# A change to a kernel

A Trainium2 kernel in Tile. Each change is traced through the code before it is run; then its result is given, and at the end why.

## The inputs

The reference program's inputs, by name, type and shape:

~~~text
x: float32 [4, 512, 512]
ctx_2048: float32 [4, 512, 512]
mask_Bx1xS2_ff0: float32 [4, 1, 512]
L0_attn_W_in: float32 [512, 1536]
L0_attn_b_in: float32 [1536]
L0_attn_W_out: float32 [512, 512]
L0_attn_b_out: float32 [512]
L0_attn_gamma: float32 [512]
L0_attn_beta: float32 [512]
L0_ffn_W_q: float32 [512, 128]
L0_ffn_keys: float32 [2, 64, 64]
L0_ffn_down_embed: float32 [1024, 512]
L0_ffn_up_embed: float32 [1024, 512]
L0_ffn_gate_w: float32 [512, 2048]
L0_ffn_up_w: float32 [512, 2048]
L0_ffn_down_w: float32 [2048, 512]
~~~

## The kernel

This version passes the check below.

~~~python
from contextlib import ExitStack
import numpy as np
import concourse.bass as bass
import concourse.tile as tile
from concourse import mybir
from concourse.masks import make_identity
from concourse._compat import with_exitstack
F32 = mybir.dt.float32
FPR = mybir.dt.float32r
BF = mybir.dt.bfloat16
I32 = mybir.dt.int32
U32 = mybir.dt.uint32
AF = mybir.ActivationFunctionType
ALU = mybir.AluOpType
AX = mybir.AxisListType
TC = dict(schedule_with_timeline_sim=True)
B, S, D = 4, 512, 512
P = 128
NT = S // P
KC = D // P
FF = 2048
NPAIR = FF // 256
NKEY = 64
TOPK = 8
NEXP = 1024
LN_EPS = 1e-5
FP8_MAX = 448.0
BUD = 2.4
NG = 8
ET = mybir.EngineType
ORDER1 = {ET.PE}
ORDER2 = {ET.PE}
def f32(ap):
    return ap.bitcast(F32)
@with_exitstack
def kernel_body(
    ctx: ExitStack,
    tc: tile.TileContext,
    x: bass.AP,
    ctx_in: bass.AP,
    mask: bass.AP,
    w_in: bass.AP,
    b_in: bass.AP,
    w_out: bass.AP,
    b_out: bass.AP,
    gamma: bass.AP,
    beta: bass.AP,
    w_q: bass.AP,
    keys: bass.AP,
    table: bass.AP,
    gate_w: bass.AP,
    up_w: bass.AP,
    down_w: bass.AP,
    trig: bass.AP,
    out: bass.AP,
):
    nc = tc.nc
    ve, sc, gp, pe = nc.vector, nc.scalar, nc.gpsimd, nc.tensor
    def pool(name, bufs, **kw):
        return ctx.enter_context(tc.tile_pool(name=name, bufs=bufs, **kw))
    const = pool("const", 1)
    xp = pool("xp", 1)
    wm = pool("wm", 12)
    ot = pool("ot", 10)
    raw = pool("raw", 3)
    xtp = pool("xtp", 4)
    xh = pool("xh", 4)
    vp = pool("vp", 2)
    yq = pool("yq", 2)
    qb = pool("qb", 2)
    qt = pool("qt", 1)
    yt = pool("yt", 8)
    bm = pool("bm", 1)
    sm = pool("sm", 3)
    psA = pool("psA", 4, space=bass.MemoryType.PSUM)
    psB = pool("psB", 2, space=bass.MemoryType.PSUM)
    psC = pool("psC", 2, space=bass.MemoryType.PSUM)
    cnt = [0]
    def T(pl, shape, dt=F32, tag="t"):
        cnt[0] += 1
        import sys
        fr = sys._getframe(1)
        if fr.f_code.co_name in ("acc",):
            fr = fr.f_back
        loc = fr.f_locals
        lab = fr.f_code.co_name + "".join(f"_{k}{loc[k]}" for k in ("b", "p", "t", "f", "c", "kc", "pr") if isinstance(loc.get(k), int))
        return pl.tile(shape, dt, tag=tag, name=f"{lab}_{tag}{cnt[0]}")
    def acc(pl):
        return T(pl, [P, 512])
    X = [[T(xp, [P, D], F32, f"x{b}_{t}") for t in range(NT)] for b in range(B)]
    def load_x(b):
        for t in range(NT):
            nc.sync.dma_start(X[b][t], x[b, t * P : (t + 1) * P, :])
    w_in_r = w_in.rearrange("(k p) f -> p k f", p=P)
    w_out_r = w_out.rearrange("(h k p) f -> h p k f", h=2, p=P)
    def split(dst_hi, dst_lo, src, lo_eng):
        h = sc.copy(dst_hi, src)
        lo_eng.tensor_tensor(dst_lo, src, f32(dst_hi), ALU.subtract)
        return h
    load_x(0)
    in_raw = {}
    def load_in(c):
        r = T(ot, [P, KC, 256])
        nc.sync.dma_start(r, w_in_r[:, :, c * 256 : (c + 1) * 256])
        in_raw[c] = r
    load_in(2)
    gcol = T(const, [P, KC], F32, "gcol")
    bcol = T(const, [P, KC], F32, "bcol")
    qcol = T(const, [P, 12], F32, "qcol")
    with nc.allow_non_contiguous_dma(reason="small columns"):
        nc.scalar.dma_start(gcol, gamma.rearrange("(k p) -> p k", p=P))
        nc.scalar.dma_start(bcol, beta.rearrange("(k p) -> p k", p=P))
        nc.scalar.dma_start(qcol, b_in.rearrange("(k p) -> p k", p=P))
    load_in(3)
    load_in(4)
    load_in(5)
    load_x(1)
    trg = T(ot, [P, 2, S])
    nc.sync.dma_start(trg, trig.rearrange("p (c s) -> p c s", c=2))
    load_in(0)
    load_in(1)
    bo = T(bm, [P, D])
    nc.sync.dma_start(bo, b_out.rearrange("(o f) -> o f", o=1).broadcast_to([P, D]))
    wq = T(const, [P, KC, P], F32, "wq")
    nc.sync.dma_start(wq, w_q.rearrange("(k p) f -> p k f", p=P))
    keyT = T(const, [P, 2, NKEY], F32, "keyT")
    for h in range(2):
        nc.sync.dma_start(keyT[h * 64 : (h + 1) * 64], keys.rearrange("t d k -> d t k"))
    ident = T(const, [P, P], F32, "ident")
    make_identity(nc, ident)
    identb = T(const, [P, P], BF, "identb")
    gp.tensor_copy(identb, ident)
    mhalf = T(const, [P, 8], F32, "mhalf")
    gp.memset(mhalf, -0.5)
    ones = T(const, [P, P], F32, "ones")
    gp.memset(ones, 1.0)
    iota8 = T(const, [P, TOPK], F32, "iota8")
    for m in range(TOPK):
        gp.memset(iota8[:, m : m + 1], float(m))
    amx = T(const, [P, B * NT], F32, "amx")
    amc = T(const, [P, 2 * B], F32, "amc")
    sc_col = T(const, [P, 8], F32, "sccol")
    WI = {}
    def split_in(c, eng):
        h, l = T(wm, [P, KC, 256], FPR), T(wm, [P, KC, 256], FPR)
        split(h, l, in_raw[c], eng)
        WI[c] = (h, l)
    def w_in_chunk(c):
        h, l = WI[c // 2]
        cs = slice((c % 2) * P, (c % 2 + 1) * P)
        return [(h[:, k, cs], l[:, k, cs]) for k in range(KC)]
    oh, ol = [None] * KC, [None] * KC
    gates = {}
    def gate(inst, key):
        if key in gates:
            tc.add_manual_dep(
                getattr(inst, "ins", inst),
                gates[key],
                mybir.DependencyInfo(mybir.DependencyClass.NoSync, mybir.DependencyReason.DATA),
                reason="slots",
            )
    def mark(inst, key):
        gates[key] = getattr(inst, "ins", inst).name
    def load_wout():
        for h2 in range(2):
            r = T(raw, [P, 2, 512])
            nc.sync.dma_start(r, w_out_r[h2])
            h, l = T(ot, [P, 2, 512], FPR), T(ot, [P, 2, 512], FPR)
            gate(split(h, l, r, gp), "kv1")
            for j in range(2):
                oh[2 * h2 + j] = h[:, j, :]
                ol[2 * h2 + j] = l[:, j, :]
    def mm3(ps, triples, start=True, stop=True):
        n = len(triples)
        last = None
        for i, (lh, ll, rh, rl) in enumerate(triples):
            pe.matmul(ps, lh, rh, start=start and i == 0, stop=False)
            pe.matmul(ps, lh, rl, start=False, stop=False)
            last = pe.matmul(ps, ll, rh, start=False, stop=stop and i == n - 1)
        return last
    def stats(mv, src):
        st = T(sm, [P, 6], F32, "st")
        ve.bn_stats(st, src)
        ve.bn_aggr(mv, st)
    def rstd(rs, var, n):
        v = T(sm, [P, n], F32, f"vpe{n}")
        ve.tensor_scalar(v, var, LN_EPS, None, ALU.add)
        gp.tensor_tensor(rs, v, mhalf[:, 0:n], ALU.pow)
    LN = {}
    def ln_a(key, src):
        mv = T(sm, [P, 2], F32, "mv")
        stats(mv, src)
        rs = T(sm, [P, 1], F32, "rs")
        rstd(rs, mv[:, 1:2], 1)
        LN[key] = (mv, rs)
    def ln_b(key, dst, src):
        mv, rs = LN.pop(key)
        ve.tensor_scalar(dst, src, mv[:, 0:1], rs, ALU.subtract, ALU.mult)
    XTh, XTl = [None] * B, [None] * B
    ln_state = {}
    def ln1_a(b, ts):
        if b not in ln_state:
            ln_state[b] = (
                T(sm, [P, NT, 2], F32, "mv4"),
                T(sm, [P, NT], F32, "rs4"),
                [T(xh, [P, D]) for _ in range(NT)],
            )
        mv, rs, xn = ln_state[b]
        for t in ts:
            stats(mv[:, t, :], X[b][t])
        t0, n = ts[0], len(ts)
        rstd(rs[:, t0 : t0 + n], mv[:, t0 : t0 + n, 1], n)
    def ln1_b(b, ts):
        mv, rs, xn = ln_state[b]
        for t in ts:
            ve.tensor_scalar(
                xn[t], X[b][t], mv[:, t, 0:1], rs[:, t : t + 1], ALU.subtract, ALU.mult
            )
    def ln1_bias(b, t):
        gp.tensor_tensor(X[b][t], X[b][t], bo, ALU.add)
    def ln1_transpose(b, kc):
        if kc == 0:
            XTh[b], XTl[b] = T(xtp, [P, KC, S], FPR), T(xtp, [P, KC, S], FPR)
        xn = ln_state[b][2]
        ps = acc(psC)
        for t in range(NT):
            pe.transpose(ps[:, t * P : (t + 1) * P], xn[t][:, kc * P : (kc + 1) * P], ident)
        v = T(vp, [P, S])
        sc.activation(v, ps, AF.Identity, bias=bcol[:, kc : kc + 1], scale=gcol[:, kc : kc + 1])
        sc.copy(XTh[b][:, kc, :], v)
        ve.tensor_tensor(XTl[b][:, kc, :], v, f32(XTh[b][:, kc, :]), ALU.subtract)
    KV = {}
    def kv_chunk(b, w, c):
        ps = acc(psA)
        ch = 4 * (w + 1) + c
        wc = w_in_chunk(ch)
        last = mm3(
            ps, [(wc[k][0], wc[k][1], XTh[b][:, k, :], XTl[b][:, k, :]) for k in range(KC)]
        )
        if c % 2 == 0:
            KV[b, w, c // 2] = T(ot, [P, 2, S])
        bias = qcol[:, ch : ch + 1]
        last = sc.activation(KV[b, w, c // 2][:, c % 2, :], ps, AF.Identity, bias=bias)
        q = T(yt, [P, S])
        sc.activation(q, ps, AF.Square, bias=bias)
        if c == 0:
            KV[b, w] = q
        else:
            gp.tensor_tensor(KV[b, w], KV[b, w], q, ALU.add)
        return last
    Acol = {}
    CH = {}
    def chain_a(b):
        pss = acc(psC)
        for w in range(2):
            for t in range(NT):
                pe.matmul(
                    pss[:, w * NT + t : w * NT + t + 1],
                    KV[b, w][:, t * P : (t + 1) * P],
                    ones[:, 0:1],
                    start=True,
                    stop=True,
                )
        ss = T(sm, [P, 8], F32, "ss")
        ve.tensor_copy(ss, pss[:, 0:8])
        rr = T(sm, [P, 8], F32, "rr")
        gp.tensor_tensor(rr, ss, mhalf, ALU.pow)
        CH[b] = rr
    def chain_b(b):
        rr = CH[b]
        r4 = T(sm, [P, NT], F32, "r4")
        ve.tensor_tensor(r4, rr[:, 0:NT], rr[:, NT : 2 * NT], ALU.mult)
        dg = T(yq, [P, NT, P])
        ve.tensor_tensor(
            dg,
            ident.unsqueeze(1).broadcast_to([P, NT, P]),
            r4.unsqueeze(2).broadcast_to([P, NT, P]),
            ALU.mult,
        )
        psr = acc(psC)
        pe.matmul(psr, ones, dg.rearrange("p t c -> p (t c)"), start=True, stop=True)
        CH[b] = psr
    def chain_c(b):
        rb = CH[b].unsqueeze(1).broadcast_to([P, 2, S])
        K0, K2, V0, V2 = KV[b, 0, 0], KV[b, 0, 1], KV[b, 1, 0], KV[b, 1, 1]
        ve.tensor_tensor(K0, K0, rb, ALU.mult)
        xc = T(ot, [P, 2, S])
        gp.tensor_tensor(xc[:, 0, :], K0[:, 0, :], V0[:, 1, :], ALU.mult)
        gp.tensor_tensor(xc[:, 1, :], K0[:, 1, :], V0[:, 0, :], ALU.mult)
        gp.tensor_tensor(xc[:, 0, :], xc[:, 0, :], xc[:, 1, :], ALU.add)
        ve.tensor_tensor(K2, K2, rb, ALU.mult)
        CH[b] = (xc, T(sm, [P, 8], F32, "am"))
    def ttr(b, o, i0, i1, a):
        am = CH[b][1]
        ve.tensor_tensor_reduce(o, i0, i1, 1.0, 0.0, ALU.mult, ALU.add, am[:, a : a + 1])
    def chain_d(b):
        K0, K2, V2 = KV[b, 0, 0], KV[b, 0, 1], KV[b, 1, 1]
        for j in range(2):
            ttr(b, V2[:, j, :], K2[:, j, :], V2[:, j, :], 2 + j)
    def chain_e(b):
        xc, am = CH[b]
        K0, V0 = KV[b, 0, 0], KV[b, 1, 0]
        ttr(b, V0, K0, V0, 4)
        ve.tensor_tensor(V0[:, 0, :], V0[:, 0, :], V0[:, 1, :], ALU.subtract)
        ttr(b, V0[:, 0, :], V0[:, 0, :], trg[:, 0, :], 5)
        ttr(b, xc[:, 0, :], xc[:, 0, :], trg[:, 1, :], 6)
        ve.tensor_tensor(am[:, 5:6], am[:, 5:6], am[:, 6:7], ALU.subtract)
        ve.tensor_tensor(am[:, 0:1], am[:, 4:5], am[:, 5:6], ALU.add)
        ve.tensor_tensor(am[:, 1:2], am[:, 4:5], am[:, 5:6], ALU.subtract)
        ve.tensor_scalar(am[:, 0:2], am[:, 0:2], 0.25, 0.5, ALU.mult, ALU.add)
        ve.tensor_scalar(am[:, 2:4], am[:, 2:4], 0.5, 0.5, ALU.mult, ALU.add)
        Acol[b] = am
    YT = {}
    def q_chunk(b, c):
        ps = acc(psB)
        wc = w_in_chunk(c)
        mm3(ps, [(wc[k][0], wc[k][1], XTh[b][:, k, :], XTl[b][:, k, :]) for k in range(KC)])
        y = T(yq, [P, S])
        ve.tensor_scalar(y, ps, qcol[:, c : c + 1], Acol[b][:, c : c + 1], ALU.add, ALU.mult)
        h, l = T(yt, [P, S], FPR), T(yt, [P, S], FPR)
        sc.copy(h, y)
        i = gp.tensor_tensor(l, y, f32(h), ALU.subtract)
        YT.setdefault(b, []).append((h, l))
        return i
    OP = {}
    def out_mm(b, t, ks):
        if t not in OP:
            OP[t] = acc(psA)
        cs = slice(t * P, (t + 1) * P)
        mm3(
            OP[t],
            [(YT[b][k][0][:, cs], YT[b][k][1][:, cs], oh[k], ol[k]) for k in ks],
            start=ks[0] == 0,
            stop=ks[-1] == KC - 1,
        )
    def out_a(b, t):
        ps = OP.pop(t)
        xt = X[b][t]
        ve.scalar_tensor_tensor(xt, xt, 2.0, ps, ALU.mult, ALU.add)
        ln_a((b, t), xt)
    def out_b(b, t):
        xt = X[b][t]
        ln_b((b, t), xt, xt)
        ve.tensor_reduce(
            amx[:, b * NT + t : b * NT + t + 1], xt, AX.X, ALU.max, apply_absolute_value=True
        )
    GM = {}
    def gmax_a(src):
        m = T(sm, [P, 1], F32, "gm")
        ve.tensor_reduce(m, src, AX.X, ALU.max)
        ps = acc(psC)
        pe.transpose(ps[0:1, 0:P], m, ident)
        GM["p"] = ps
    def gmax_b():
        ps = GM["p"]
        m1 = T(sm, [1, 1], F32, "gm1")
        ve.tensor_reduce(m1, ps[0:1, 0:P], AX.X, ALU.max)
        ve.tensor_scalar(m1, m1, 1e-12, None, ALU.max)
        ve.reciprocal(m1, m1)
        ve.tensor_scalar(m1, m1, FP8_MAX, None, ALU.mult)
        ps2 = acc(psC)
        pe.matmul(ps2[:, 0:1], ones[0:1, :], m1, start=True, stop=True)
        GM["q"] = ps2
    def gmax_c(c):
        ve.tensor_copy(sc_col[:, c : c + 1], GM["q"][:, 0:1])
        ve.tensor_scalar(
            sc_col[:, c + 1 : c + 2], sc_col[:, c : c + 1], float(2.0**20), None, ALU.mult
        )
    def quantize(dst, src, col):
        y = T(yq, [P, 512])
        i = sc.activation(y, src, AF.Copy, scale=sc_col[:, col : col + 1])
        m = T(xh, [P, 512])
        sc.activation(m, y, AF.Copy, scale=float(2.0**20))
        mi = m.bitcast(I32)
        ve.tensor_scalar(mi, mi, 0x7F800000, 0x00400000, ALU.bitwise_and, ALU.bitwise_or)
        ve.scalar_tensor_tensor(y, m, 1.5 * 2.0**14, y, ALU.max, ALU.add)
        ve.scalar_tensor_tensor(dst, m, 1.5 * 2.0**14, y, ALU.max, ALU.subtract, reverse1=True)
        return i
    ctx_r = ctx_in.rearrange("b (k p) f -> b p k f", p=P)
    def ctx_amax(b, h):
        r = T(raw, [P, 2, 512])
        nc.sync.dma_start(r, ctx_r[b, :, 2 * h : 2 * h + 2, :])
        ve.tensor_reduce(
            amc[:, 2 * b + h : 2 * b + h + 1], r, AX.XY, ALU.max, apply_absolute_value=True
        )
    CQ = {}
    def ctx_quant(b, k):
        if k == 0:
            CQ[b] = T(raw if b == 0 else ot, [P, KC, 512], BF)
        if k % 2 == 0:
            CQ[b, "r"] = T(raw, [P, 2, 512])
            nc.sync.dma_start(CQ[b, "r"], ctx_r[b, :, k : k + 2, :])
        quantize(CQ[b][:, k, :], CQ[b, "r"][:, k % 2, :], 2)
    CT = {}
    def c_quant(b, t):
        xt = X[b][t]
        if t == 0:
            mk = T(bm, [P, D])
            nc.sync.dma_start(mk, mask[b].broadcast_to([P, D]))
            CQ[b, "m"] = mk
        q = T(qb, [P, D], BF)
        quantize(q, xt, 0)
        gp.tensor_tensor(xt, xt, CQ[b, "m"], ALU.add)
        CT[b, t] = q
    def c_tr(b, t):
        q = CT.pop((b, t))
        pst = T(psC, [P, KC, P], BF)
        for k in range(KC):
            pe.transpose(pst[:, k, :], q[:, k * P : (k + 1) * P], identb)
        qT = T(qt, [P, KC, P], BF)
        sc.copy(qT, pst)
        CT[b, t] = qT
    def c_mm(b, t, pool=None):
        xt = X[b][t]
        qT = CT.pop((b, t))
        ps = acc(pool or psC)
        for k in range(KC):
            pe.matmul(ps, qT[:, k, :], CQ[b][:, k, :], start=k == 0, stop=k == KC - 1)
        ve.scalar_tensor_tensor(xt, ps, sc_col[:, 4:5], xt, ALU.mult, ALU.add)
        ln_a((b, t), xt)
    def c_norm(b, t):
        ln_b((b, t), X[b][t], X[b][t])
    def x2_transpose(b, t, build, q, pool=None):
        src = X[b][t]
        ps = acc(pool or psC)
        for kc in range(KC):
            pe.transpose(ps[:, kc * P : (kc + 1) * P], src[:, kc * P : (kc + 1) * P], ident)
        psv = ps.rearrange("p (k c) -> p k c", k=KC)
        if build:
            if t == 0:
                XTh[b], XTl[b] = T(xtp, [P, KC, S], FPR), T(xtp, [P, KC, S], FPR)
            cs = slice(t * P, (t + 1) * P)
            hi = XTh[b][:, :, cs]
            sc.copy(hi, psv)
            ve.tensor_tensor(XTl[b][:, :, cs], psv, f32(hi), ALU.subtract)
        if q:
            xf = T(vp, [P, KC, P])
            sc.copy(xf, psv)
            CT[b, t] = xf
    Z = {}
    def query(b, t):
        xf = CT.pop((b, t))
        ps = acc(psC)
        for k in range(KC):
            pe.matmul(ps[:, 0:P], wq[:, k, :], xf[:, k, :], start=k == 0, stop=k == KC - 1)
        if t == 0:
            Z[b] = T(ot, [P, S, 2])
            gp.memset(Z[b], 0.0)
        for h in range(2):
            hs = slice(h * 64, (h + 1) * 64)
            sc.copy(Z[b][hs, t * P : (t + 1) * P, h], ps[hs, 0:P])
    gate_r = gate_w.rearrange("(k p) f -> p k f", p=P)
    up_r = up_w.rearrange("(k p) f -> p k f", p=P)
    down_r = down_w.rearrange("(f p) d -> p f d", p=P)
    WP = {}
    WR = {}
    def load_w(key, pr, w):
        fs = slice(pr * 256, (pr + 1) * 256)
        src = (gate_r[:, :, fs], up_r[:, :, fs], down_r[:, 2 * pr : 2 * pr + 2, :])[w]
        r = T(raw, [P] + [int(v) for v in src.shape[1:]])
        nc.sync.dma_start(r, src)
        WR[key, pr, w] = r
    def split_w(key, pr, w):
        r = WR.pop((key, pr, w))
        h, l = T(wm, list(r.shape), FPR), T(wm, list(r.shape), FPR)
        gate(split(h, l, r, gp), "kv3")
        WP[key, pr, w] = (h, l)
    ACCS = {}
    def mlp_mm(b, f, w):
        pr, j = f // 2, f % 2
        fs = slice(j * P, (j + 1) * P)
        h, l = WP[b, pr, w]
        ps = acc(psB)
        mm3(
            ps,
            [(h[:, k, fs], l[:, k, fs], XTh[b][:, k, :], XTl[b][:, k, :]) for k in range(KC)],
        )
        return ps
    def mlp_silu(psg):
        s = T(vp, [P, S])
        sc.activation(s, psg, AF.Silu)
        return s
    def mlp_h(s, psu):
        hh = T(yq, [P, S])
        ve.tensor_tensor(hh, s, psu, ALU.mult)
        h, l = T(yt, [P, S], FPR), T(yt, [P, S], FPR)
        sc.copy(h, hh)
        ve.tensor_tensor(l, hh, f32(h), ALU.subtract)
        return h, l
    def mlp_down(b, f, hl, ts):
        pr, j = f // 2, f % 2
        wh, wl = WP[b, pr, 2]
        if b not in ACCS:
            ACCS[b] = [acc(psA) for _ in range(NT)]
        for t in ts:
            cs = slice(t * P, (t + 1) * P)
            mm3(
                ACCS[b][t],
                [(hl[0][:, cs], hl[1][:, cs], wh[:, j, :], wl[:, j, :])],
                start=f == 0,
                stop=f == 2 * NPAIR - 1,
            )
    def final_add(b, t):
        ve.tensor_tensor(X[b][t], X[b][t], ACCS[b][t], ALU.add)
    def final_a(b, t):
        ln_a((b, t), X[b][t])
    def final_b(b, t):
        o = T(xh, [P, D])
        ln_b((b, t), o, X[b][t])
        nc.sync.dma_start(out[b, t * P : (t + 1) * P, :], o)
    R = {}
    def route_scores(tb):
        p, half = tb // 2, tb % 2
        blk = T(xh, [P, 512])
        ublk = blk.bitcast(U32)
        v8 = lambda tl, c: tl[:, c : c + 32].rearrange("p (a k) -> p a k", k=8)
        v16 = lambda tl, c: tl[:, c : c + 64].rearrange("p (a t k) -> p a t k", t=2, k=8)
        ps = acc(psC)
        for tt in range(NT):
            for t in range(2):
                z = Z[p + 2 * t].rearrange("p j h -> p (j h)")
                c = half * NT + tt
                pe.matmul(
                    ps[:, (tt * 2 + t) * 64 : (tt * 2 + t + 1) * 64],
                    z[:, c * P : (c + 1) * P],
                    keyT[:, t, :],
                    start=True,
                    stop=True,
                )
        s = T(vp, [P, NT, 2, 64])
        sc.copy(s, ps.rearrange("p (a t k) -> p a t k", a=4, t=2))
        R[tb] = dict(
            s=s,
            m8=v16(blk, 0),
            s8=v8(blk, 64),
            e=v8(blk, 96),
            uf=v8(blk, 128),
            xf=v8(blk, 160),
            sel=(v8(blk, 192), v8(blk, 224)),
            i8=v16(ublk, 256),
            pk=v8(ublk, 320),
            u=v8(ublk, 352),
        )
    def route_top(tb, tts):
        r = R[tb]
        for tt in tts:
            for t in range(2):
                ve.max(r["m8"][:, tt, t, :], r["s"][:, tt, t, :])
                ve.max_index(r["i8"][:, tt, t, :], r["m8"][:, tt, t, :], r["s"][:, tt, t, :])
    def route_topk(tb):
        r = R[tb]
        al = T(xh, [P, NT, 8, 8])
        for tt in range(NT):
            ve.tensor_tensor(
                al[:, tt],
                r["m8"][:, tt, 0, :].unsqueeze(2).broadcast_to([P, 8, 8]),
                r["m8"][:, tt, 1, :].unsqueeze(1).broadcast_to([P, 8, 8]),
                ALU.add,
            )
            flat = al[:, tt].rearrange("p a b -> p (a b)")
            ve.max(r["s8"][:, tt, :], flat)
            ve.max_index(r["pk"][:, tt, :], r["s8"][:, tt, :], flat)
        e = r["e"]
        ve.tensor_tensor(
            e, r["s8"], r["s8"][:, :, 0:1].broadcast_to([P, NT, 8]), ALU.subtract
        )
        sc.activation(e, e, AF.Exp)
    def route_pick(tb):
        r = R[tb]
        for t, (op, a) in enumerate(((ALU.logical_shift_right, 3), (ALU.bitwise_and, 7))):
            u, uf, xf, so = r["u"], r["uf"], r["xf"], r["sel"][t]
            ve.tensor_scalar(u, r["pk"], a, None, op)
            ve.tensor_copy(uf, u)
            ve.tensor_copy(xf, r["i8"][:, :, t, :])
            oh8 = T(xh, [P, NT, 8, 8])
            ve.tensor_tensor(
                oh8.rearrange("p a k m -> p (a k) m"),
                uf.rearrange("p a k -> p (a k)").unsqueeze(2).broadcast_to([P, 32, 8]),
                iota8.unsqueeze(1).broadcast_to([P, 32, 8]),
                ALU.is_equal,
            )
            ve.tensor_tensor(oh8, oh8, xf.unsqueeze(2).broadcast_to([P, NT, 8, 8]), ALU.mult)
            ve.tensor_reduce(so, oh8, AX.X, ALU.add)
    def route_finish(tb):
        r = R[tb]
        ix, e, near, far = r["uf"], r["e"], r["xf"], r["sel"][0]
        ve.scalar_tensor_tensor(ix, r["sel"][0], float(NKEY), r["sel"][1], ALU.mult, ALU.add)
        idx = T(const, [P, NT, 8], U32, f"idx_{tb}")
        ve.tensor_copy(idx, ix)
        ve.tensor_scalar(near, ix, float(NEXP - 1), None, ALU.is_lt)
        sm8 = T(sm, [P, NT], F32, "sm8")
        ve.tensor_reduce(sm8, e, AX.X, ALU.add)
        ve.reciprocal(sm8, sm8)
        w = T(const, [P, NT, 9], F32, f"w_{tb}")
        ve.tensor_tensor(e, e, sm8.unsqueeze(2).broadcast_to([P, NT, 8]), ALU.mult)
        ve.tensor_tensor(w[:, :, 0:8], e, near, ALU.mult)
        ve.tensor_tensor(far, e, w[:, :, 0:8], ALU.subtract)
        ve.tensor_reduce(w[:, :, 8:9], far, AX.X, ALU.add)
        R[tb] = (w, idx)
    EX = {}
    G = []
    LAST = {}
    def load_last():
        g = T(ot, [P, 2 * D])
        nc.sync.dma_start(g, table[NEXP - 1 : NEXP, :].broadcast_to([P, 2 * D]))
        LAST["g"] = g
    def make_gather():
        for i in range(NG):
            g = T(ot if i < 6 else wm, [P, 2 * D])
            gate(gp.memset(g, 0.0), "q3")
            G.append(g)
    GRP = [(0, 1), (2, 3), (4, 5), (6, 7, 8)]
    def expert_gather(b, t, gi):
        _, idx = R[b]
        for k in GRP[gi]:
            if k == 8:
                EX[b, t, 8] = LAST["g"]
                continue
            n = EX.get("n", 0)
            EX["n"] = n + 1
            g = G[n % NG]
            gp.indirect_dma_start(
                out=g,
                out_offset=None,
                in_=table,
                in_offset=bass.IndirectOffsetOnAxis(ap=idx[:, t, k : k + 1], axis=0),
                bounds_check=NEXP - 2,
                oob_is_err=False,
            )
            EX[b, t, k] = g
    def expert_dots(b, t, gi):
        dots = T(sm, [P, 3], F32, "dots")
        n = len(GRP[gi])
        for j, k in enumerate(GRP[gi]):
            g = EX[b, t, k]
            junk = T(vp, [P, D]) if k == 8 else g[:, 0:D]
            ve.tensor_tensor_reduce(
                junk, X[b][t], g[:, 0:D], 1.0, 0.0, ALU.mult, ALU.add, dots[:, j : j + 1]
            )
        ew = T(sm, [P, 3], F32, "ew")
        sc.activation(ew[:, 0:n], dots[:, 0:n], AF.Silu)
        EX[b, t, gi, "w"] = ew
    def expert_axpy(b, t, gi):
        ks = GRP[gi]
        ew = EX[b, t, gi, "w"]
        xt = X[b][t]
        w = R[b][0]
        n = len(ks)
        ve.tensor_tensor(ew[:, 0:n], ew[:, 0:n], w[:, t, ks[0] : ks[0] + n], ALU.mult)
        if gi == 0:
            EX["acc"] = T(xh, [P, D])
        a = EX["acc"]
        for j, k in enumerate(ks):
            ve.scalar_tensor_tensor(
                xt if k == 8 else a,
                EX[b, t, k][:, D:],
                ew[:, j : j + 1],
                xt if k == 0 else a,
                ALU.mult,
                ALU.add,
            )
    split_in(2, ve)
    ln1_a(0, [0, 1])
    ln1_a(0, [2, 3])
    ln1_b(0, [0, 1, 2, 3])
    for kc in range(KC):
        ln1_transpose(0, kc)
    split_in(3, ve)
    split_in(4, gp)
    split_in(5, gp)
    gp.tensor_scalar(bo, bo, 0.5, None, ALU.mult)
    def do(side, i):
        for fn, *args in side.get(i, []):
            fn(*args)
    def kv(b, side):
        for i in range(8):
            last = kv_chunk(b, i // 4, i % 4)
            do(side, i)
        mark(last, f"kv{b}")
    def qout(b, side, oside):
        for c in range(NT):
            i = q_chunk(b, c)
            do(side, c)
        mark(i, f"q{b}")
        last = b == B - 1
        for t in range(2 if last else NT):
            out_mm(b, t, range(0, KC - 1))
            do(oside, t)
        for t in range(NT):
            out_mm(b, t, range(KC) if last and t > 1 else range(KC - 1, KC))
            out_a(b, t)
            if t > 0:
                out_b(b, t - 1)
            do(oside, NT + t)
        out_b(b, NT - 1)
    def merge(*ds):
        r = {}
        for d in ds:
            for k, v in d.items():
                r.setdefault(k, []).extend(v)
        return r
    def ln_side(b, i0):
        return {
            i0: [(ln1_a, b, [0, 1])],
            i0 + 1: [(ln1_a, b, [2, 3])],
            i0 + 2: [(ln1_b, b, [0, 1])],
            i0 + 3: [(ln1_b, b, [2, 3])],
        }
    def xt_side(b, i0):
        return {i0 + k: [(ln1_transpose, b, k)] for k in range(KC)}
    def bias_side(b, i0):
        return {i0 + t: [(ln1_bias, b, t)] for t in range(NT)}
    chain = lambda b: {
        0: [(chain_a, b)],
        1: [(chain_b, b)],
        2: [(chain_c, b)],
        3: [(chain_d, b)],
        4: [(chain_e, b)],
    }
    chain_q = lambda b: {k: v for k, v in chain(b).items() if k < 4}
    chain_o = lambda b: {0: [(chain_e, b)]}
    cq = lambda b, i0: {i0 + k: [(ctx_quant, b, k)] for k in range(KC)}
    kv(0, merge(ln_side(1, 0), xt_side(1, 4)))
    split_in(0, ve)
    split_in(1, ve)
    load_x(2)
    load_x(3)
    amax_side = lambda i0, u0, n: {i0 + i: [(ctx_amax, (u0 + i) // 2, (u0 + i) % 2)] for i in range(n)}
    kv(1, merge(chain(0), ln_side(2, 4), bias_side(0, 4), amax_side(5, 0, 3)))
    load_wout()
    qout(0, chain_q(1), merge(chain_o(1), xt_side(2, 0)))
    gm = {5: [(gmax_a, amc)], 6: [(gmax_b,)], 7: [(gmax_c, 2)]}
    kv(2, merge(ln_side(3, 0), bias_side(1, 4), amax_side(0, 3, 5), gm))
    qout(1, chain_q(2), merge(chain_o(2), xt_side(3, 0)))
    kv(3, merge(bias_side(2, 0), bias_side(3, 4), cq(0, 1)))
    qout(2, chain_q(3), chain_o(3))
    for w in range(3):
        load_w(0, 0, w)
    m1 = tc.manual_schedule(engines=ORDER1)
    m1.__enter__()
    qout(3, {w: [(split_w, 0, 0, w)] for w in range(3)}, {})
    make_gather()
    load_last()
    gmax_a(amx)
    gmax_b()
    gmax_c(0)
    cc = sc_col[:, 4:5]
    ve.tensor_tensor(cc, sc_col[:, 0:1], sc_col[:, 2:3], ALU.mult)
    ve.reciprocal(cc, cc)
    for i in range(NT + 3):
        if i < NT:
            c_quant(0, i)
            c_tr(0, i)
        if 0 < i <= NT:
            c_mm(0, i - 1, psA)
        if 1 < i <= NT + 1:
            c_norm(0, i - 2)
            x2_transpose(0, i - 2, True, True, psB)
        if i > 2:
            query(0, i - 3)
    m1.__exit__(None, None, None)
    jobs = []
    def job(stages, after=(), start=0, name=""):
        j = {"st": list(stages), "pos": 0, "ready": start, "after": tuple(after), "name": name}
        jobs.append(j)
        return j
    finished = lambda j: j["pos"] == len(j["st"])
    def run_stage(j, slot):
        cost, gap, fn = j["st"][j["pos"]]
        fn()
        j["pos"] += 1
        j["ready"] = slot + gap
        return cost
    def run_slot(slot, budget):
        for j in jobs:
            while not finished(j) and j["ready"] <= slot and budget > 0:
                if any(not done(slot) for done in j["after"]):
                    break
                budget -= run_stage(j, slot)
        jobs[:] = [j for j in jobs if not finished(j)]
        return budget
    fin = lambda j, gap=1: lambda slot: finished(j) and j["ready"] - j["st"][-1][1] + gap <= slot
    past = lambda j, n: lambda slot: j["pos"] >= n
    W3 = 3 * 2 * NPAIR
    def job_cross(b, build, q, pre=(), start=0, quant=True):
        if quant:
            cqs = job(
                [(1.55, 1, lambda k=k: ctx_quant(b, k)) for k in range(KC)], pre, start, f"cq{b}"
            )
            pre = list(pre) + [fin(cqs, 0)]
        out_ = []
        for t in range(NT):
            st = [
                (1.55, 2, lambda t=t: c_quant(b, t)),
                (0.0, 1, lambda t=t: c_tr(b, t)),
                (1.4, 3, lambda t=t: c_mm(b, t)),
                (0.35, 1, lambda t=t: c_norm(b, t)),
                (0.65 if build else 0.0, 2, lambda t=t: x2_transpose(b, t, build, q)),
            ]
            if q:
                st.append((0.0, 1, lambda t=t: query(b, t)))
            after = list(pre)
            if t >= 1:
                after.append(past(out_[t - 1], 1))
            if t >= 2:
                after.append(past(out_[t - 2], 3))
            out_.append(job(st, after, start, f"cross{b}_{t}"))
        return out_
    def job_routing(tb, after):
        st = [
            (0.0, 1, lambda: route_scores(tb)),
            (1.3, 0, lambda: route_top(tb, (0, 1))),
            (1.3, 0, lambda: route_top(tb, (2, 3))),
            (1.6, 0, lambda: route_topk(tb)),
            (2.4, 0, lambda: route_pick(tb)),
            (1.0, 1, lambda: route_finish(tb)),
        ]
        return job(st, after, 0, f"route{tb}")
    groups = []
    def job_experts(b, after):
        for t in range(NT):
            for gi in range(4):
                dep = list(after(t))
                if groups:
                    dep.append(past(groups[-1], 1))
                if len(groups) >= NG // 2:
                    dep.append(fin(groups[-(NG // 2)]))
                groups.append(
                    job(
                        [
                            (0.0, 3, lambda t=t, gi=gi: expert_gather(b, t, gi)),
                            (1.5 if gi < 3 else 2.2, 1, lambda t=t, gi=gi: expert_dots(b, t, gi)),
                            (1.4 if gi < 3 else 2.0, 1, lambda t=t, gi=gi: expert_axpy(b, t, gi)),
                        ],
                        dep,
                        0,
                        f"exp{b}_{t}_{gi}",
                    )
                )
    def job_final(b, start):
        for t in range(NT):
            job(
                [
                    (0.8, 3, lambda t=t: final_a(b, t)),
                    (0.4, 1, lambda t=t: final_b(b, t)),
                ],
                start=start,
            )
    def job_build(b, start, build, q):
        st = [(0.65 if build else 0.0, 2, lambda t=t: x2_transpose(b, t, build, q)) for t in range(NT)]
        if q:
            qs = [(0.0, 1, lambda t=t: query(b, t)) for t in range(NT)]
            st = [y for x in zip(st, qs) for y in x]
        return job(st, start=start, name=f"build{b}")
    order = [0, 1, 2, 3]
    steps = [(b, pr, w) for b in order for pr in range(NPAIR) for w in range(3)]
    loaded, ready = 3, 3
    x2 = job_cross(2, False, True)
    r0 = job_routing(0, [fin(j) for j in x2[:2]])
    job_experts(0, lambda t: [fin(r0)])
    x1 = job_cross(1, True, False)
    for bi, b in enumerate(order):
        if bi > 0:
            pb = order[bi - 1]
            late = [j["name"] for j in jobs if j["name"].startswith(f"exp{pb}")]
            if bi == 1:
                late += [j["name"] for j in jobs if j["name"].startswith("cross1")]
            if bi > 1:
                late += [j["name"] for j in jobs if j["name"] == f"build{b}"]
            if late:
                print("LATE", late)
            while any(j["name"] in late for j in jobs):
                for j in list(jobs):
                    if not finished(j):
                        run_stage(j, bi * W3)
                        if finished(j):
                            jobs.remove(j)
                        break
            for t in range(NT):
                final_add(pb, t)
            job_final(pb, bi * W3)
        if bi == 1:
            r1 = job_routing(1, [])
            job_experts(1, lambda t: [fin(r1)])
            q1 = job_build(1, W3, False, True)
            q1["after"] = (fin(r1),)
            b2 = job_build(2, W3, True, False)
            x3 = job_cross(3, False, True, [fin(q1)], W3)
            r2 = job_routing(2, [fin(q1)] + [fin(j) for j in x3[:2]])
            job_experts(2, lambda t: [fin(r2), fin(b2)])
            r3 = job_routing(3, [fin(q1)] + [fin(j) for j in x3])
        if bi == 2:
            b3 = job_build(3, 2 * W3, True, False)
            job_experts(3, lambda t: [fin(r3), fin(b3)])
        nf = 2 * NPAIR
        pend = []
        budget = 0.0
        for f in range(nf):
            base = bi * W3 + 3 * f
            hold = bi == len(order) - 1 and f >= nf - 2
            for sl in range(3):
                slot = base + sl
                budget = min(budget, 1.0) + BUD
                if loaded < len(steps) and (2 * loaded <= slot + 12):
                    load_w(*steps[loaded])
                    loaded += 1
                if ready < loaded and (2 * ready <= slot + 5):
                    split_w(*steps[ready])
                    ready += 1
                if sl == 0:
                    sg = mlp_silu(mlp_mm(b, f, 0))
                elif sl == 1:
                    hl = mlp_h(sg, mlp_mm(b, f, 1))
                elif pend and not hold:
                    mlp_down(b, *pend.pop(), range(NT))
                budget = run_slot(slot, budget)
            pend.append((f, hl))
        if bi < len(order) - 1:
            mlp_down(b, *pend.pop(), range(NT))
    while jobs:
        run_slot(4 * W3, 100.0)
    m2 = tc.manual_schedule(engines=ORDER2)
    m2.__enter__()
    for t in range(NT):
        for f, hl in pend:
            mlp_down(b, f, hl, [t])
        final_add(b, t)
        final_a(b, t)
        if t > 0:
            final_b(b, t - 1)
    final_b(b, NT - 1)
    m2.__exit__(None, None, None)
_INS = [
    "x",
    "ctx_2048",
    "mask_Bx1xS2_ff0",
    "L0_attn_W_in",
    "L0_attn_b_in",
    "L0_attn_W_out",
    "L0_attn_b_out",
    "L0_attn_gamma",
    "L0_attn_beta",
    "L0_ffn_W_q",
    "L0_ffn_keys",
    "table",
    "L0_ffn_gate_w",
    "L0_ffn_up_w",
    "L0_ffn_down_w",
    "trig",
]
_OUTS = [((4, 512, 512), "float32")]
def _layout(inputs):
    a = {k: np.asarray(v) for k, v in inputs.items()}
    rot = D // 2
    perm = np.concatenate([np.arange(0, rot, 2), np.arange(1, rot, 2), np.arange(rot, D)])
    cols = np.concatenate([perm, D + perm, 2 * D + perm])
    a["L0_attn_W_in"] = a["L0_attn_W_in"][:, cols]
    a["L0_attn_b_in"] = a["L0_attn_b_in"][cols]
    a["L0_attn_W_out"] = a["L0_attn_W_out"][perm, :]
    a["table"] = np.concatenate([a.pop("L0_ffn_down_embed"), a.pop("L0_ffn_up_embed")], axis=1)
    inv = np.float32(1) / np.power(10000.0, np.arange(0, rot, 2) / rot).astype(np.float32)
    ang = (np.arange(S, dtype=np.float32)[:, None] * inv[None, :]).astype(np.float64)
    a["trig"] = np.concatenate([np.cos(2 * ang).T, np.sin(2 * ang).T], axis=1).astype(np.float32)
    return a
def kernel(**inputs):
    import concourse.bacc as _bacc
    import concourse.tile as _tile
    from concourse.bass_utils import run_bass_kernel_spmd as _run
    data = _layout(inputs)
    nc = _bacc.Bacc("TRN2", target_bir_lowering=False, num_devices=1)
    arrays, args = {}, []
    for name in _INS:
        a = np.ascontiguousarray(data[name])
        arrays[f"in_{name}_dram"] = a
        args.append(
            nc.dram_tensor(
                f"in_{name}_dram", a.shape, mybir.dt.from_np(a.dtype), kind="ExternalInput"
            ).ap()
        )
    for i, (shape, dtype) in enumerate(_OUTS):
        args.append(
            nc.dram_tensor(
                f"out_{i}_dram", shape, mybir.dt.from_np(np.dtype(dtype)), kind="ExternalOutput"
            ).ap()
        )
    with _tile.TileContext(nc, **TC) as tc:
        kernel_body(tc, *args)
    r = _run(nc, [arrays], core_ids=[0])
    return r.results[0]["out_0_dram"]
~~~

## The check

Each version is built for the chip and then run in the instruction-level simulator with its race detector on. The run must end, and the outputs must be finite and agree with the reference within bounds. A version can fail by a data race, a semaphore race, a deadlock, NaN or inf, wrong values, a read of memory that it has not written, or a refusal by the build. The simulator fills memory that was never written with NaN and refuses most reads of bytes that still belong to an earlier tile. Tile gives a tile its slot at its first write; tiles of one tag take their slots in the order in which the code first writes them, while other ready work may be reordered; a deadlock over slots is found when the kernel is built. The race detector takes semaphore waits and drains, with what follows from them, as order. Queue order serves between TensorE's matmuls and transposes, except in the row-tile case below; on another engine it does not order a compute instruction's write after an earlier compute instruction's read, whatever the distance. It also counts as data races, when nothing orders them, two engines on one PSUM bank and 32-partition quadrant, reads included; two matmuls from different row tiles of one tiling mode into one bank and quadrant; and two Pool instructions in which different Q7 cores both read or both write the same 16 partitions, the cores being counted from each operand's start partition. A wait on an engine's compute instruction covers its earlier compute instructions. Most reads of SBUF or PSUM bytes last written under another tensor's name are refused, padding included.

## Change 1, to the kernel above

~~~diff
--- before.py
+++ after.py
@@ -348,24 +348,17 @@
     def gmax_a(src):
         m = T(sm, [P, 1], F32, "gm")
         ve.tensor_reduce(m, src, AX.X, ALU.max)
+        dg = T(yq, [P, P])
+        ve.tensor_scalar(dg, ident, m, None, ALU.mult)
         ps = acc(psC)
-        pe.transpose(ps[0:1, 0:P], m, ident)
+        pe.matmul(ps[:, 0:P], ones, dg, start=True, stop=True)
         GM["p"] = ps
-    def gmax_b():
-        ps = GM["p"]
-        m1 = T(sm, [1, 1], F32, "gm1")
-        ve.tensor_reduce(m1, ps[0:1, 0:P], AX.X, ALU.max)
-        ve.tensor_scalar(m1, m1, 1e-12, None, ALU.max)
-        ve.reciprocal(m1, m1)
-        ve.tensor_scalar(m1, m1, FP8_MAX, None, ALU.mult)
-        ps2 = acc(psC)
-        pe.matmul(ps2[:, 0:1], ones[0:1, :], m1, start=True, stop=True)
-        GM["q"] = ps2
-    def gmax_c(c):
-        ve.tensor_copy(sc_col[:, c : c + 1], GM["q"][:, 0:1])
-        ve.tensor_scalar(
-            sc_col[:, c + 1 : c + 2], sc_col[:, c : c + 1], float(2.0**20), None, ALU.mult
-        )
+    def gmax_b(c):
+        s = sc_col[:, c : c + 1]
+        ve.tensor_reduce(s, GM["p"][:, 0:P], AX.X, ALU.max)
+        ve.tensor_scalar(s, s, 1e-12, None, ALU.max)
+        ve.reciprocal(s, s)
+        ve.tensor_scalar(s, s, FP8_MAX, None, ALU.mult)
     def quantize(dst, src, col):
         y = T(yq, [P, 512])
         i = sc.activation(y, src, AF.Copy, scale=sc_col[:, col : col + 1])
@@ -443,7 +436,7 @@
         ps = acc(psC)
         for k in range(KC):
             pe.matmul(ps[:, 0:P], wq[:, k, :], xf[:, k, :], start=k == 0, stop=k == KC - 1)
-        if t == 0:
+        if b not in Z:
             Z[b] = T(ot, [P, S, 2])
             gp.memset(Z[b], 0.0)
         for h in range(2):
@@ -476,6 +469,14 @@
             [(h[:, k, fs], l[:, k, fs], XTh[b][:, k, :], XTl[b][:, k, :]) for k in range(KC)],
         )
         return ps
+    def mlp_half(ps, b, f, w, hf):
+        fs = slice((f % 2) * P, (f % 2 + 1) * P)
+        h, l = WP[b, f // 2, w]
+        cs = slice(hf * 256, (hf + 1) * 256)
+        mm3(
+            ps[:, cs],
+            [(h[:, k, fs], l[:, k, fs], XTh[b][:, k, cs], XTl[b][:, k, cs]) for k in range(KC)],
+        )
     def mlp_silu(psg):
         s = T(vp, [P, S])
         sc.activation(s, psg, AF.Silu)
@@ -607,7 +608,7 @@
     def make_gather():
         for i in range(NG):
             g = T(ot if i < 6 else wm, [P, 2 * D])
-            gate(gp.memset(g, 0.0), "q3")
+            gp.memset(g, 0.0)
             G.append(g)
     GRP = [(0, 1), (2, 3), (4, 5), (6, 7, 8)]
     def expert_gather(b, t, gi):
@@ -729,7 +730,7 @@
     kv(1, merge(chain(0), ln_side(2, 4), bias_side(0, 4), amax_side(5, 0, 3)))
     load_wout()
     qout(0, chain_q(1), merge(chain_o(1), xt_side(2, 0)))
-    gm = {5: [(gmax_a, amc)], 6: [(gmax_b,)], 7: [(gmax_c, 2)]}
+    gm = {5: [(gmax_a, amc)], 6: [(gmax_b, 2)]}
     kv(2, merge(ln_side(3, 0), bias_side(1, 4), amax_side(0, 3, 5), gm))
     qout(1, chain_q(2), merge(chain_o(2), xt_side(3, 0)))
     kv(3, merge(bias_side(2, 0), bias_side(3, 4), cq(0, 1)))
@@ -739,25 +740,52 @@
     m1 = tc.manual_schedule(engines=ORDER1)
     m1.__enter__()
     qout(3, {w: [(split_w, 0, 0, w)] for w in range(3)}, {})
-    make_gather()
-    load_last()
+    Z[0] = T(ot, [P, S, 2])
+    gate(ve.memset(Z[0], 0.0), "q3")
     gmax_a(amx)
-    gmax_b()
-    gmax_c(0)
+    warm = T(sm, [P, 1], F32, "warm")
+    gate(sc.activation(warm, mhalf[:, 0:1], AF.Silu), "q3")
+    gmax_b(0)
     cc = sc_col[:, 4:5]
     ve.tensor_tensor(cc, sc_col[:, 0:1], sc_col[:, 2:3], ALU.mult)
     ve.reciprocal(cc, cc)
-    for i in range(NT + 3):
-        if i < NT:
-            c_quant(0, i)
-            c_tr(0, i)
-        if 0 < i <= NT:
-            c_mm(0, i - 1, psA)
-        if 1 < i <= NT + 1:
-            c_norm(0, i - 2)
-            x2_transpose(0, i - 2, True, True, psB)
-        if i > 2:
-            query(0, i - 3)
+    xt = lambda t: x2_transpose(0, t, True, True, psB if t < 2 else psC)
+    HP = {}
+    def half(f, w, h):
+        if (f, w) not in HP:
+            HP[f, w] = acc(psB if f == 0 else psA)
+        mlp_half(HP[f, w], 0, f, w, h)
+    c_quant(0, 0)
+    c_quant(0, 1)
+    c_tr(0, 0)
+    c_mm(0, 0, psA)
+    c_tr(0, 1)
+    c_mm(0, 1, psA)
+    c_quant(0, 2)
+    c_norm(0, 0)
+    xt(0)
+    c_quant(0, 3)
+    c_norm(0, 1)
+    xt(1)
+    c_tr(0, 2)
+    c_mm(0, 2, psA)
+    query(0, 0)
+    query(0, 1)
+    c_tr(0, 3)
+    c_mm(0, 3, psA)
+    c_norm(0, 2)
+    half(0, 0, 0)
+    xt(2)
+    c_norm(0, 3)
+    half(0, 1, 0)
+    xt(3)
+    half(1, 0, 0)
+    half(1, 1, 0)
+    query(0, 2)
+    query(0, 3)
+    for f in range(2):
+        for w in range(2):
+            half(f, w, 1)
     m1.__exit__(None, None, None)
     jobs = []
     def job(stages, after=(), start=0, name=""):
@@ -856,7 +884,8 @@
     steps = [(b, pr, w) for b in order for pr in range(NPAIR) for w in range(3)]
     loaded, ready = 3, 3
     x2 = job_cross(2, False, True)
-    r0 = job_routing(0, [fin(j) for j in x2[:2]])
+    gj = job([(0.0, 0, make_gather), (0.0, 0, load_last)], [fin(j) for j in x2])
+    r0 = job_routing(0, [fin(gj)])
     job_experts(0, lambda t: [fin(r0)])
     x1 = job_cross(1, True, False)
     for bi, b in enumerate(order):
@@ -908,12 +937,13 @@
                     split_w(*steps[ready])
                     ready += 1
                 if sl == 0:
-                    sg = mlp_silu(mlp_mm(b, f, 0))
+                    sg = mlp_silu(HP.get((f, 0)) if bi == 0 and f < 2 else mlp_mm(b, f, 0))
                 elif sl == 1:
-                    hl = mlp_h(sg, mlp_mm(b, f, 1))
+                    hl = mlp_h(sg, HP.get((f, 1)) if bi == 0 and f < 2 else mlp_mm(b, f, 1))
                 elif pend and not hold:
                     mlp_down(b, *pend.pop(), range(NT))
-                budget = run_slot(slot, budget)
+                if slot >= 4:
+                    budget = run_slot(slot, budget)
             pend.append((f, hl))
         if bi < len(order) - 1:
             mlp_down(b, *pend.pop(), range(NT))
~~~

### Trace

1. The diff in order:
   - `gmax_a` builds `dg` (pool yq, [P,P]) and does one ones-matmul into psC.
   - `gmax_b(c)` works in place on `sc_col[:, c]`. `gmax_c`, tag gm1 and column c+1 go.
   - `query` makes `Z[b]` on `b not in Z`.
   - `mlp_half` is new.
   - `make_gather` loses its "q3" gate.
   - `gm` has two entries.
   - m1 gets an early `Z[0]`, `warm`, a rewritten cross order, and `HP` tiles in psB/psA.
   - Gathers become job `gj`, and r0 waits on it.
   - f = 0 and 1 of b = 0 read `HP`. `run_slot` starts at slot 4.

2. Does the new maximum give the same scale? `dg = ident * m` holds m[j] on the diagonal, and `ones.T @ dg` puts m[j] in column j of all 128 partitions. The reduce over `GM["p"][:, 0:P]` reads exactly the 128 columns written. The floor, reciprocal and 448 follow. The input `amc` has 8 columns: units 0–2 are written in kv(1), units 3–7 at kv(2) i = 0..4, and `gmax_a` runs at i = 5. `amx` is complete after `out_b(3, 3)`. The values agree.

3. Does anything still read column c+1? `quantize` reads only `sc_col[:, col]` with col 0 or 2, and takes 2^20 as an immediate. Columns 1 and 3 have no reader. Column 4 comes from columns 0 and 2, both written. `m` is a [P,1] fp32 scalar in SBUF, and the reduce has one PSUM input on VectorE, which is legal.

4. `Z[0]`: `ve.memset` covers [P,S,2] before any `query(0, t)`, and the ScalarE copies fill only one half of the partitions per h, so the zeros survive. For b = 1, 2, 3 the first query still makes and clears the tile. The gate names "q3", which `qout(3)` marks before this line. The edge now runs from a Pool instruction to VectorE and to ScalarE. It is an ordering edge and carries no data: that Pool instruction writes a yt tile, which neither gated instruction touches. `warm` reads the initialised `mhalf` and has no reader.

5. Slots of `ot` (10): do the late gathers overfill it? Traced order is Z[0], CQ[2], Z[2], perhaps CQ[1], then G0–G5 and LAST. `gj` waits for all four x2 jobs, so every reader of CQ[2] precedes the memsets. Live then: Z0, Z2, CQ1, six G and LAST, which is 10. Later Z1 waits on r1, which ends Z0 and Z2; CQ3 and Z3 give 7 + 3 = 10. The weights oh/ol, `trg` and KV of b = 3 have their last readers in or before qout(3). The count is full but not over.

6. Slots of `wm` (12): G6 and G7 now arrive amid weight steps. `2 * ready <= slot + 5` makes N = floor((slot+5)/2)+1 steps ready.
   - Slot 6pr+1: steps 3pr-1..3pr+3 are live, five.
   - Slot 6pr+3: the old down step was used at slot 6pr+2, leaving 3pr..3pr+4, five.
   - Slot 6pr+5: gate and up are gone, four.

   Five steps take 10 tiles, plus 2 makes 12. Each slot needed is freed by readers traced earlier, so no cycle forms.

7. PSUM in m1. psB: xt(0), xt(1), then HP[0,0], HP[0,1]. psA: four `c_mm`, then HP[1,0], HP[1,1]. psC: `c_tr`, queries, xt(2), xt(3). Could the four `ACCS[0]` block behind HP in psA? At f = 0 `pend` is empty, so the first `mlp_down` is at slot 5. Silu read HP[1,0] at slot 3 and `mlp_h` read HP[1,1] at slot 4. Both are freed by earlier code. At slot 6 `mlp_mm` takes psB after HP[0,*] was read at slots 0 and 1.

8. Does the second half's start damage the first? Each HP tile is its own 2 KiB bank. Half 0 finishes its 12 matmuls into columns 0:256 before half 1 opens columns 256:512. The Trainium skill's PSUM page says `first_mm` clears bits over the bank and keeps the data; a group that is already complete therefore loses nothing. TensorE order is pinned inside m1, and no two groups of one bank are open together.

9. Operands of the halves: half 0 reads XTh/XTl columns 0:256, written by xt(0) and xt(1) before it. Half 1 comes after xt(2) and xt(3). `WP[0,0,0]` and `WP[0,0,1]` come from the `split_w` side entries of qout(3). Rows f = 0 and 1 take columns 0:128 and 128:256 of the same 256-wide step. All bytes have their writer, and the `HP.get` keys (0..1, 0..1) all exist.

10. Small pools in m1. qt (1): `c_tr`/`c_mm` always alternate. qb (2): `c_quant(0, 2)` follows `c_tr(0, 0)`, and `c_quant(0, 3)` follows `c_tr(0, 1)`. vp (2): xf0 and xf1 are read by queries 0 and 1 before xt(2) and xt(3) write, and queries 2 and 3 precede the Silu tiles. Tags mv and rs (3): at most two norms are open. yq: `dg` is read at once by its matmul. Each wait points backwards.

11. Gather use: could `expert_gather` run with `G` empty? r0 waits on `fin(gj)`, and experts on r0. In the forced loop at bi = 1 the list order x2, gj, r0, experts holds as well. `LAST["g"]` is set by gj's second stage. The dropped gate only frees the scheduler; the memsets still wait for their slots, which are granted in traced order. Skipping `run_slot` below slot 4 only delays jobs.

12. No fault is found. The riskiest new access is the split accumulation in HP, closed by the completed first group and the reads at slots 0–4 ahead of ACCS. The full pools ot and wm come next, closed by `[fin(j) for j in x2]` and the 10 + 2 count. A residual doubt is the cross-engine ordering edge, on which the Trainium skill does not say. The forecast is a pass.

Verdict before the run: it passes the check (chance of passing: 82 in 100).

### Result

The version deadlocked.

~~~text
DeadlockException: Deadlock detected!
Tile load_last_t712_3089 (needed by I-3090, InstDMACopy from kernel.py::606) is waiting for a slot of tag 't' of pool 'ot' (bufs=10); all of that tag's slots are held by ctx_quant_b1_t516_2333, ctx_quant_b2_t512_2323, make_gather_t704_3073, make_gather_t705_3075, make_gather_t706_3077, make_gather_t707_3079, make_gather_t708_3081, make_gather_t709_3083, query_b2_t0_t653_2845, tile_decoder_kernel_kc3_t431_1980.
Tile c_tr_b1_t1_t608_2673 (needed by I-2674, InstTensorCopy from kernel.py::404) is waiting for a slot of tag 't' of pool 'qt' (bufs=1); all of that tag's slots are held by c_tr_b1_t0_t606_2666.
Tile c_mm_b1_t0_t612_2698 (needed by I-2699, InstMatmult from kernel.py::411) is waiting for a slot of tag 't' of pool 'psC' (bufs=2); all of that tag's slots are held by c_tr_b1_t1_t607_2668, c_tr_b2_t2_t610_2691.
Tile c_quant_b1_t3_t657_2865 (needed by I-2872, InstTensorScalarPtr from kernel.py::370) is waiting for a slot of tag 't' of pool 'qb' (bufs=2); all of that tag's slots are held by c_quant_b1_t2_t637_2780, c_quant_b2_t3_t602_2652.
Tile mlp_mm_b0_f7_pr3_t692_2999 (needed by I-3000, InstMatmult from kernel.py::177) is waiting for a slot of tag 't' of pool 'psB' (bufs=2); all of that tag's slots are held by mlp_mm_b0_f6_pr3_t661_2876, mlp_mm_b0_f6_pr3_t674_2926.
Tile make_gather_t710_3085 (needed by I-3086, InstMemset from kernel.py::611) is waiting for a slot of tag 't' of pool 'wm' (bufs=12); all of that tag's slots are held by split_w_pr3_t596_2629, split_w_pr3_t597_2630, split_w_pr3_t622_2726, split_w_pr3_t623_2727, split_w_pr3_t650_2824, split_w_pr3_t651_2825, split_w_pr4_t672_2922, split_w_pr4_t673_2923, split_w_pr4_t690_2995, split_w_pr4_t691_2996, split_w_pr4_t702_3057, split_w_pr4_t703_3058.
[cut]
~~~

## Trying a fix

The `ot` line is a consequence: `CQ[2]` stays held because crossing 2 is stuck. The loop is in the `qt` and `psC` lines. By tile number the traced order is `c_tr(1, 0)` (qt t606), `c_tr(1, 1)` (psC t607, qt t608), `c_tr(2, 2)` (psC t610), `c_mm(1, 0)` (psC t612). t606 is freed by `c_mm(1, 0)`, which needs psC; both psC slots hold transposes whose copies need the one qt slot. Likely `if slot >= 4` set this off: it moves both crossings, which no dependency separates, to a new phase. `past` bounds only tiles of one batch. A repair must stop two batches from mixing; making `x1` wait for `x2` also bounds qb. `x3` already waits for `q1`, with cross1 finished at `bi == 1`. The message is cut.

~~~diff
--- before.py
+++ after.py
@@ -888,5 +888,5 @@
     r0 = job_routing(0, [fin(gj)])
     job_experts(0, lambda t: [fin(r0)])
-    x1 = job_cross(1, True, False)
+    x1 = job_cross(1, True, False, [fin(j) for j in x2])
     for bi, b in enumerate(order):
         if bi > 0:
~~~

Within one batch at most two transposes precede the older multiply, so one psC slot stays free for it. `CQ[1]` now follows G0-G5 and `LAST`, and Z0, Z2, six G, LAST and CQ1 still make 10 in ot. The risk is that crossing 1 runs late in the forced loop, beside weight loads in raw; there wm still has room for two splits. A second fault behind the cut message weighs against it somewhat. Chance of passing: 76 in 100.

The patched version passed the check.

The pass confirms that separating crossing 1 from crossing 2 clears the deadlock, and that no second fault follows in the check; the patched version was not run on a chip. It does not test that `if slot >= 4` set the fault off. The patch adds more order than needed: it also holds back `ctx_quant(1, k)` and gives up the overlap of both crossings. Emitting `c_tr` and `c_mm` as one stage in `job_cross` is a narrower place, untested; it would let the batches mix, so the claim above that a repair must stop this is too strict.

## Why change 1 failed

Tile's rule decides the case: tiles of one tag are first written in code order. So the order in which `run_slot` emits the stages fixes the order of slots. `c_tr` has cost 0, and cross2 jobs stand ahead of cross1 jobs in the list. Before the change nothing in the code kept the batches apart either.

On a chip. The build stops while the instructions are being ordered, so no program exists and nothing reaches a chip.

The trace in hindsight. Step 10 stopped short: "qt (1): `c_tr`/`c_mm` always alternate" holds in m1, but the job scheduler was never tested against the same pool. Step 11 then dismissed the line that likely matters: skipping `run_slot` "only delays jobs". The delay also changes the budget, and with it the order in which stages of both batches are emitted.

Step 5 was right that the readers of `CQ[2]` are emitted before the memsets, and the pass bears out that ot was not overfilled, though with `CQ[1]` now after `LAST`. In the failing version the tile numbers put `CQ[1]` ahead of `Z[2]`, the reverse of the step's list. Step 6 counts five weight steps in code order; the six in the message are held while an earlier `mlp_mm` waits for psB, which is no fault in that count.

To carry over. When a change shifts the start or budget of a software job scheduler, rerun the slots by hand and check the emitted order against each small pool, here one `qt` slot and two `psC` slots. "Only later" can mean a different order.
